# First full version of a fused adaLN block (attention with four heads, then a mixture-of-experts FFN), written with hand-placed semaphores across all five engines

A Trainium2 kernel in raw Bass, reviewed for correctness before it was run.

## The reference

~~~python
import numpy as np
import jax
import jax.numpy as jnp
def _softmax(x, axis=-1):
    return jax.nn.softmax(x, axis=axis)
def _gelu(x):
    return jax.nn.gelu(x, approximate=True)
def _silu(x):
    return jax.nn.silu(x)
def _sigmoid(x):
    return jax.nn.sigmoid(x)
def _layernorm(x, axis=-1, eps=1e-05):
    m = jnp.mean(x, axis=axis, keepdims=True)
    v = jnp.var(x, axis=axis, keepdims=True)
    return (x - m) / jnp.sqrt(v + eps)
def _scatter_add(tgt, idx, src, axis=0):
    return tgt.at[idx].add(src)
def _segment_sum(src, seg, n):
    return jax.ops.segment_sum(src, seg, n)
kernel_name = 'mk_adaln_d1_jaxref_r8_5cd684'
def setup_inputs(seed: int=0):
    np.random.seed(seed)
    _w = jnp.asarray
    def _L0_attn_setup():
        import jax, jax.numpy as jnp
        import numpy as np
        D_MODEL = 128
        HEAD_DIM = 32
        MEMORY_SIZE = 64
        SPARSITY_RATIO = 0.1
        NEG_INF = -1000000000.0
        def _full_attention(x, qkv_w, scale):
            qkv = x @ qkv_w
            q, k, v = jnp.split(qkv, 3, axis=-1)
            scores = jnp.einsum('bsh,bth->bst', q, k) * scale
            probs = jax.nn.softmax(scores, axis=-1)
            return probs @ v
        def _sparse_global_attention(x, qkv_w, scale):
            qkv = x @ qkv_w
            q, k, v = jnp.split(qkv, 3, axis=-1)
            scores = jnp.einsum('bsh,bth->bst', q, k) * scale
            seq_len = x.shape[1]
            k_sparse = max(1, int(seq_len * SPARSITY_RATIO))
            topk_vals, _ = jax.lax.top_k(scores, k_sparse)
            kth = topk_vals[..., -1:]
            masked = jnp.where(scores >= kth, scores, NEG_INF)
            probs = jax.nn.softmax(masked, axis=-1)
            return probs @ v
        def _memory_head(x, memory_bank, memory_proj_w, mem_out_w, mem_out_b):
            x_proj = x @ memory_proj_w
            mem_scores = jnp.einsum('bsh,mh->bsm', x_proj, memory_bank)
            mem_weights = jax.nn.softmax(mem_scores, axis=-1)
            retrieved = jnp.einsum('bsm,mh->bsh', mem_weights, memory_bank)
            combined = jnp.concatenate([x_proj, retrieved], axis=-1)
            return combined @ mem_out_w + mem_out_b
        def _prediction_head(x, pred_in_w, pred_in_b, pred1_w, pred1_b, pred2_w, pred2_b):
            h = x @ pred_in_w + pred_in_b
            h = h @ pred1_w + pred1_b
            h = jax.nn.gelu(h, approximate=False)
            return h @ pred2_w + pred2_b
        key = jax.random.key(seed)
        ks = jax.random.split(key, 16)
        s = lambda fan_in: 1.0 / np.sqrt(fan_in)
        inp = {'x': jax.random.normal(ks[0], (2, 512, D_MODEL), dtype=jnp.float32), 'local_qkv_w': jax.random.uniform(ks[1], (D_MODEL, 3 * HEAD_DIM), minval=-s(D_MODEL), maxval=s(D_MODEL)), 'sparse_qkv_w': jax.random.uniform(ks[2], (D_MODEL, 3 * HEAD_DIM), minval=-s(D_MODEL), maxval=s(D_MODEL)), 'memory_bank': jax.random.normal(ks[3], (MEMORY_SIZE, HEAD_DIM), dtype=jnp.float32), 'memory_proj_w': jax.random.uniform(ks[4], (D_MODEL, HEAD_DIM), minval=-s(D_MODEL), maxval=s(D_MODEL)), 'mem_out_w': jax.random.uniform(ks[5], (2 * HEAD_DIM, HEAD_DIM), minval=-s(2 * HEAD_DIM), maxval=s(2 * HEAD_DIM)), 'mem_out_b': jax.random.uniform(ks[6], (HEAD_DIM,), minval=-s(2 * HEAD_DIM), maxval=s(2 * HEAD_DIM)), 'pred_in_w': jax.random.uniform(ks[7], (D_MODEL, HEAD_DIM), minval=-s(D_MODEL), maxval=s(D_MODEL)), 'pred_in_b': jax.random.uniform(ks[8], (HEAD_DIM,), minval=-s(D_MODEL), maxval=s(D_MODEL)), 'pred1_w': jax.random.uniform(ks[9], (HEAD_DIM, 2 * HEAD_DIM), minval=-s(HEAD_DIM), maxval=s(HEAD_DIM)), 'pred1_b': jax.random.uniform(ks[10], (2 * HEAD_DIM,), minval=-s(HEAD_DIM), maxval=s(HEAD_DIM)), 'pred2_w': jax.random.uniform(ks[11], (2 * HEAD_DIM, HEAD_DIM), minval=-s(2 * HEAD_DIM), maxval=s(2 * HEAD_DIM)), 'pred2_b': jax.random.uniform(ks[12], (HEAD_DIM,), minval=-s(2 * HEAD_DIM), maxval=s(2 * HEAD_DIM)), 'warboss_w': jax.random.uniform(ks[13], (4 * HEAD_DIM, D_MODEL), minval=-s(4 * HEAD_DIM), maxval=s(4 * HEAD_DIM)), 'warboss_b': jax.random.uniform(ks[14], (D_MODEL,), minval=-s(4 * HEAD_DIM), maxval=s(4 * HEAD_DIM))}
        return inp
    _L0_attn_in = _L0_attn_setup()
    def _L0_ffn_setup():
        import jax, jax.numpy as jnp
        import numpy as np
        B, S, D, F, E, NS, K = (2, 128, 128, 512, 8, 8, 2)
        FS = F // NS
        key = jax.random.key(seed)
        ks = jax.random.split(key, 8)
        scale = 0.02
        return {'hidden_states': jax.random.normal(ks[0], (B, S, D), jnp.float32), 'gate_W': jax.random.normal(ks[1], (E, D), jnp.float32) * scale, 'w1_e': jax.random.normal(ks[2], (E, D, F), jnp.float32) * scale, 'w3_e': jax.random.normal(ks[3], (E, D, F), jnp.float32) * scale, 'w2_e': jax.random.normal(ks[4], (E, F, D), jnp.float32) * scale, 'w1_s': jax.random.normal(ks[5], (NS, D, FS), jnp.float32) * scale, 'w3_s': jax.random.normal(ks[6], (NS, D, FS), jnp.float32) * scale, 'w2_s': jax.random.normal(ks[7], (NS, FS, D), jnp.float32) * scale}
    _L0_ffn_in = _L0_ffn_setup()
    _L0_c = _w((lambda *s: np.random.randn(*s).astype(np.float32) * 0.05)(2, 128))
    _L0_wmod = _w((lambda *s: np.random.randn(*s).astype(np.float32) * 0.05)(128, 6 * 128) * 128 ** (-0.5))
    _d = {'L0_attn_x': _L0_attn_in['x'], 'L0_attn_local_qkv_w': _L0_attn_in['local_qkv_w'], 'L0_attn_sparse_qkv_w': _L0_attn_in['sparse_qkv_w'], 'L0_attn_memory_bank': _L0_attn_in['memory_bank'], 'L0_attn_memory_proj_w': _L0_attn_in['memory_proj_w'], 'L0_attn_mem_out_w': _L0_attn_in['mem_out_w'], 'L0_attn_mem_out_b': _L0_attn_in['mem_out_b'], 'L0_attn_pred_in_w': _L0_attn_in['pred_in_w'], 'L0_attn_pred_in_b': _L0_attn_in['pred_in_b'], 'L0_attn_pred1_w': _L0_attn_in['pred1_w'], 'L0_attn_pred1_b': _L0_attn_in['pred1_b'], 'L0_attn_pred2_w': _L0_attn_in['pred2_w'], 'L0_attn_pred2_b': _L0_attn_in['pred2_b'], 'L0_attn_warboss_w': _L0_attn_in['warboss_w'], 'L0_attn_warboss_b': _L0_attn_in['warboss_b'], 'L0_ffn_gate_W': _L0_ffn_in['gate_W'], 'L0_ffn_w1_e': _L0_ffn_in['w1_e'], 'L0_ffn_w3_e': _L0_ffn_in['w3_e'], 'L0_ffn_w2_e': _L0_ffn_in['w2_e'], 'L0_ffn_w1_s': _L0_ffn_in['w1_s'], 'L0_ffn_w3_s': _L0_ffn_in['w3_s'], 'L0_ffn_w2_s': _L0_ffn_in['w2_s'], 'L0_c': _L0_c, 'L0_wmod': _L0_wmod}
    _x0 = _d['L0_attn_x']
    _d['L0_attn_x'] = jax.random.normal(jax.random.fold_in(jax.random.key(seed), 1), (2, 1024, 128), dtype=_x0.dtype)
    del _x0
    return _d
def reference(L0_attn_x, L0_attn_local_qkv_w, L0_attn_sparse_qkv_w, L0_attn_memory_bank, L0_attn_memory_proj_w, L0_attn_mem_out_w, L0_attn_mem_out_b, L0_attn_pred_in_w, L0_attn_pred_in_b, L0_attn_pred1_w, L0_attn_pred1_b, L0_attn_pred2_w, L0_attn_pred2_b, L0_attn_warboss_w, L0_attn_warboss_b, L0_ffn_gate_W, L0_ffn_w1_e, L0_ffn_w3_e, L0_ffn_w2_e, L0_ffn_w1_s, L0_ffn_w3_s, L0_ffn_w2_s, L0_c, L0_wmod):
    def _L0_attn_ref(x, local_qkv_w, sparse_qkv_w, memory_bank, memory_proj_w, mem_out_w, mem_out_b, pred_in_w, pred_in_b, pred1_w, pred1_b, pred2_w, pred2_b, warboss_w, warboss_b):
        import jax, jax.numpy as jnp
        import numpy as np
        D_MODEL = 128
        HEAD_DIM = 32
        MEMORY_SIZE = 64
        SPARSITY_RATIO = 0.1
        NEG_INF = -1000000000.0
        def _full_attention(x, qkv_w, scale):
            qkv = x @ qkv_w
            q, k, v = jnp.split(qkv, 3, axis=-1)
            scores = jnp.einsum('bsh,bth->bst', q, k) * scale
            probs = jax.nn.softmax(scores, axis=-1)
            return probs @ v
        def _sparse_global_attention(x, qkv_w, scale):
            qkv = x @ qkv_w
            q, k, v = jnp.split(qkv, 3, axis=-1)
            scores = jnp.einsum('bsh,bth->bst', q, k) * scale
            seq_len = x.shape[1]
            k_sparse = max(1, int(seq_len * SPARSITY_RATIO))
            topk_vals, _ = jax.lax.top_k(scores, k_sparse)
            kth = topk_vals[..., -1:]
            masked = jnp.where(scores >= kth, scores, NEG_INF)
            probs = jax.nn.softmax(masked, axis=-1)
            return probs @ v
        def _memory_head(x, memory_bank, memory_proj_w, mem_out_w, mem_out_b):
            x_proj = x @ memory_proj_w
            mem_scores = jnp.einsum('bsh,mh->bsm', x_proj, memory_bank)
            mem_weights = jax.nn.softmax(mem_scores, axis=-1)
            retrieved = jnp.einsum('bsm,mh->bsh', mem_weights, memory_bank)
            combined = jnp.concatenate([x_proj, retrieved], axis=-1)
            return combined @ mem_out_w + mem_out_b
        def _prediction_head(x, pred_in_w, pred_in_b, pred1_w, pred1_b, pred2_w, pred2_b):
            h = x @ pred_in_w + pred_in_b
            h = h @ pred1_w + pred1_b
            h = jax.nn.gelu(h, approximate=False)
            return h @ pred2_w + pred2_b
        scale = HEAD_DIM ** (-0.5)
        local_out = _full_attention(x, local_qkv_w, scale)
        sparse_out = _sparse_global_attention(x, sparse_qkv_w, scale)
        mem_out = _memory_head(x, memory_bank, memory_proj_w, mem_out_w, mem_out_b)
        pred_out = _prediction_head(x, pred_in_w, pred_in_b, pred1_w, pred1_b, pred2_w, pred2_b)
        combined = jnp.concatenate([local_out, sparse_out, mem_out, pred_out], axis=-1)
        return combined @ warboss_w + warboss_b
    def _L0_ffn_ref(hidden_states, gate_W, w1_e, w3_e, w2_e, w1_s, w3_s, w2_s):
        import jax, jax.numpy as jnp
        import numpy as np
        B, S, D, F, E, NS, K = (2, 128, 128, 512, 8, 8, 2)
        FS = F // NS
        b, s, d = hidden_states.shape
        e = gate_W.shape[0]
        flat = hidden_states.reshape(-1, d)
        T = flat.shape[0]
        logits = (flat @ gate_W.T).astype(jnp.float32)
        probs = jax.nn.softmax(logits, axis=-1)
        top_v, top_i = jax.lax.top_k(probs, K)
        gates = jnp.zeros((T, e), probs.dtype).at[jnp.arange(T)[:, None], top_i].set(top_v)
        g = jax.nn.silu(jnp.einsum('td,edf->etf', flat, w1_e))
        u = jnp.einsum('td,edf->etf', flat, w3_e)
        out_e = jnp.einsum('etf,efd->etd', g * u, w2_e)
        routed = jnp.einsum('te,etd->td', gates, out_e).reshape(b, s, d)
        gs = jax.nn.silu(jnp.einsum('bsd,ndf->nbsf', hidden_states, w1_s))
        us = jnp.einsum('bsd,ndf->nbsf', hidden_states, w3_s)
        shared = jnp.einsum('nbsf,nfd->bsd', gs * us, w2_s) / w1_s.shape[0]
        alpha = 0.5
        return alpha * shared + (1.0 - alpha) * routed
    x = L0_attn_x
    mod = (_silu(L0_c) @ L0_wmod).reshape(L0_c.shape[0], 6, 1, -1)
    sa, ca, ga, sb, cb, gb = (mod[:, 0], mod[:, 1], mod[:, 2], mod[:, 3], mod[:, 4], mod[:, 5])
    ga = (2 * (ga >= 0) - 1) * jnp.maximum(jnp.abs(ga), 0.25)
    gb = (2 * (gb >= 0) - 1) * jnp.maximum(jnp.abs(gb), 0.25)
    h = _layernorm(x, axis=-1) * (1 + ca) + sa
    x = x + ga * _L0_attn_ref(h, L0_attn_local_qkv_w, L0_attn_sparse_qkv_w, L0_attn_memory_bank, L0_attn_memory_proj_w, L0_attn_mem_out_w, L0_attn_mem_out_b, L0_attn_pred_in_w, L0_attn_pred_in_b, L0_attn_pred1_w, L0_attn_pred1_b, L0_attn_pred2_w, L0_attn_pred2_b, L0_attn_warboss_w, L0_attn_warboss_b)
    h = _layernorm(x, axis=-1) * (1 + cb) + sb
    x = x + gb * _L0_ffn_ref(h, L0_ffn_gate_W, L0_ffn_w1_e, L0_ffn_w3_e, L0_ffn_w2_e, L0_ffn_w1_s, L0_ffn_w3_s, L0_ffn_w2_s)
    return x
_drawn_inputs = setup_inputs
def setup_inputs(seed=0):
    import zlib
    import numpy as np
    out = dict(_drawn_inputs(seed))
    spreads = {}
    factors = {'L0_attn_local_qkv_w': 8.0,
     'L0_attn_sparse_qkv_w': 7.29,
     'L0_attn_memory_bank': 3.263,
     'L0_attn_mem_out_b': 30.677,
     'L0_attn_pred_in_w': 7.217,
     'L0_attn_pred_in_b': 8.0,
     'L0_attn_pred1_w': 7.184,
     'L0_attn_pred1_b': 8.0,
     'L0_attn_pred2_w': 6.336,
     'L0_attn_pred2_b': 31.643,
     'L0_attn_warboss_b': 13.314,
     'L0_ffn_gate_W': 8.0,
     'L0_ffn_w1_e': 8.0,
     'L0_ffn_w3_e': 8.0,
     'L0_ffn_w2_e': 8.0,
     'L0_ffn_w1_s': 8.0,
     'L0_ffn_w3_s': 8.0,
     'L0_ffn_w2_s': 8.0}
    for name, (base, spread) in spreads.items():
        noise = np.random.default_rng([zlib.crc32(name.encode()), seed]).standard_normal(out[name].shape)
        drawn = base * np.exp(spread * noise) if base else spread * noise
        out[name] = jnp.asarray(drawn.astype(out[name].dtype))
    for name, factor in factors.items():
        out[name] = (out[name] * factor).astype(out[name].dtype)
    return out
~~~

## The kernel

A first version; none has passed the check yet.

The kernel computes the whole block in one launch and keeps activations, scores and both residual streams in SBUF. Small weight products are folded beforehand, so the memory and prediction heads become a few matmuls per tile. Local and sparse attention are pipelined over PE, ACT, DVE and Pool. The top-102 search for batch 1 is hidden inside batch 0's experts. Semaphores are pre-incremented so that one wait formula holds from the first trip onward.

~~~python
from contextlib import ExitStack
import concourse.bass as bass
from concourse import mybir
F32 = mybir.dt.float32
BF16 = mybir.dt.bfloat16
ALU = mybir.AluOpType
ACT = mybir.ActivationFunctionType
X = mybir.AxisListType.X
P = 128
NEG = -3.0e38
def build(nc, io):
    x_d, out_d = io["L0_attn_x"], io["out"]
    B, S, D = x_d.shape
    HD = io["L0_attn_memory_bank"].shape[1]
    MEM = io["L0_attn_memory_bank"].shape[0]
    E, _, F = io["L0_ffn_w1_e"].shape
    NS, _, FS = io["L0_ffn_w1_s"].shape
    NT = S // P
    TT = B * NT
    FC = F // P
    KTOP = max(1, int(S * 0.1))
    ROUNDS = (KTOP + 7) // 8
    SCALE = HD ** -0.5
    GRP = 512
    NG = S // GRP
    TG = GRP // P
    assert B == 2 and D == P and NS * FS == F and HD == 32 and MEM == 64 and E == NT
    ctx = ExitStack()
    with ctx:
        def sb(name, shape, dt=F32):
            return ctx.enter_context(nc.sbuf_tensor(name, shape, dt))
        def sem(name):
            return ctx.enter_context(nc.semaphore(name))
        ident = sb("ident", [P, P])
        ones = sb("ones", [P, P])
        earlier = sb("earlier", [P, E, E])
        cT = sb("cT", [P, B])
        sig = sb("sig", [P, 2, B])
        siluc = sb("siluc", [P, B])
        silub = sb("silub", [P, B, P])
        wmod = sb("wmod", [P, 6 * P])
        mcol = sb("mcol", [P, 4, B])
        gate_rows = sb("gate_rows", [P, 2, B, P])
        wq = sb("wq", [P, 2 * HD])
        wk = sb("wk", [P, 2 * HD])
        wrow = sb("wrow", [P, 2 * HD + MEM])
        proj = sb("proj", [P, HD])
        predin = sb("predin", [P, HD])
        bank = sb("bank", [MEM, HD])
        memout = sb("memout", [2 * HD, HD])
        pred2 = sb("pred2", [2 * HD, HD])
        gateW = sb("gateW", [E, P])
        gateWT = sb("gateWT", [P, E])
        pred1 = sb("pred1", [HD, 2 * HD])
        pred1b = sb("pred1b", [2 * HD, 1])
        bcols = sb("bcols", [HD, 3])
        bwide = sb("bwide", [HD, 2, P])
        wb = sb("wb", [P, P])
        wb_mem = sb("wb_mem", [HD, P])
        wb_pred = sb("wb_pred", [HD, P])
        wbias = sb("wbias", [P, P])
        turned = sb("turned", [P, 6, P])
        ab = sb("ab", [HD, 2, P])
        wp = sb("wp", [P, 2 * HD])
        bp = sb("bp", [2 * HD, 1])
        wcomb = sb("wcomb", [P, B, P])
        wx = sb("wx", [P, B, P])
        wpr = sb("wpr", [2 * HD, B, P])
        biasg = sb("biasg", [P, B, P])
        x_sb = sb("x_sb", [P, TT, P])
        x1 = sb("x1", [P, TT, P])
        stats = sb("stats", [P, TT, 6])
        mean = sb("mean", [P, TT])
        var = sb("var", [P, TT])
        sdev = sb("sdev", [P, TT])
        rstd = sb("rstd", [P, TT])
        lt = sb("lt", [P, 2, TT])
        xh = sb("xh", [P, 2, P])
        hs = sb("hs", [P, 2, P])
        qk = sb("qk", [2 * HD, TT, 2, P])
        gelu = sb("gelu", [2 * HD, 2, P])
        v = sb("v", [P, TT, 2, HD + 1])
        om = sb("om", [P, TT, HD + MEM])
        mstat = sb("mstat", [P, 3, TT])
        qs = sb("qs", [2 * HD, 2, P])
        s_all = sb("s_all", [P, TT, S])
        smax = sb("smax", [P, TT])
        snmax = sb("snmax", [P, TT])
        thr = sb("thr", [P, TT])
        junk = sb("junk", [P, S], BF16)
        nml = sb("nml", [P, 2])
        el = sb("el", [P, 2, S])
        es = sb("es", [P, S])
        et = sb("et", [P, 3, NT, P])
        rl = sb("rl", [P, 2])
        rs = sb("rs", [P, 1])
        kwork = sb("kwork", [P, S])
        k8 = sb("k8", [P, 8])
        tick = sb("tick", [1, 1])
        gtmp, gabs = (kwork[:, h * S // 2:(h + 1) * S // 2].rearrange("p (k b d) -> p k b d", k=2, b=B) for h in range(2))
        cs = sb("cs", [P, P])
        csT = sb("csT", [P, P])
        h2T = sb("h2T", [P, S])
        lg = sb("lg", [P, NT, E])
        g1 = sb("g1", [P, NT])
        cmp1, cmp2 = (kwork[:, h * S // 2:(h + 1) * S // 2].rearrange("p (t e j) -> p t e j", t=NT, e=E) for h in range(2))
        rank = sb("rank", [P, NT, E])
        gates = sb("gates", [P, NT, E])
        w13 = sb("w13", [P, 2, 2, F])
        w2 = sb("w2", [P, 2, FC, P])
        w13s = sb("w13s", [P, 2, F])
        w2s = sb("w2s", [P, FC, P])
        silu = sb("silu", [P, 2, GRP])
        gu = [el[:, :, :].rearrange("p a (c t) -> p (a c) t", t=GRP),
              sb("gu1", [P, FC, GRP])]
        acc = sb("acc", [P, NT, P])
        pb = [ctx.enter_context(nc.psum_tensor(f"pb{n}", [P, 2, 512], F32)) for n in range(4)]
        def bank_of(n):
            return pb[n // 2][:, n % 2, :]
        names = """l_x l_wmod l_small l_w0 l_w1 l_ws cst zeroed acc0 c_exp c_silu m_ps modded
        tr_w tr_c fold_ps fold_c weights x1_0 ln_st ln_sd ln_rs
        a_xh a_tr a_hs a_pa a_qk a_gl a_pb a_ev mem_s mem_e mem_d
        b_qs b_sl b_sc b_nm b_se b_el b_pv b_rl b_no pt_tr pt_ev k_ch thr_r
        t_e t_p t_pv t_rs t_no t_cs t_ct t_cc t_xm t_x1
        t_st b_sn h_st h_sd h_rs h_xh h_tr h_hs h_cp h_lg g_sub g_exp g_ch gated
        f_up f_sg f_gu f_dn f_ac o_add out_done dve_step""".split()
        q = {n: sem(n) for n in names}
        l_w = [q["l_w0"], q["l_w1"]]
        x_v = x_d.rearrange("b (t p) d -> p (b t) d", p=P)
        out_v = out_d.rearrange("b (t p) d -> p (b t) d", p=P)
        w1_d, w3_d, w2_d = io["L0_ffn_w1_e"], io["L0_ffn_w3_e"], io["L0_ffn_w2_e"]
        def column(a):
            return a.rearrange("(a b) -> a b", b=1)
        wlo, wsp, wbo = io["L0_attn_local_qkv_w"], io["L0_attn_sparse_qkv_w"], io["L0_attn_warboss_w"]
        small = [(proj[:], io["L0_attn_memory_proj_w"]), (predin[:], io["L0_attn_pred_in_w"]),
                 (bank[:], io["L0_attn_memory_bank"]), (memout[:], io["L0_attn_mem_out_w"]),
                 (pred2[:], io["L0_attn_pred2_w"]), (gateW[:], io["L0_ffn_gate_W"]),
                 (pred1[:], io["L0_attn_pred1_w"])]
        for k, w in enumerate((wlo, wsp)):
            small += [(wq[:, HD * k:HD * k + HD], w[:, 0:HD]), (wk[:, HD * k:HD * k + HD], w[:, HD:2 * HD]),
                      (wrow[:, HD * k:HD * k + HD], w[:, 2 * HD:3 * HD])]
        small += [(wb[0:HD, :], wbo[0:HD, :]), (wb[3 * HD:4 * HD, :], wbo[HD:2 * HD, :]),
                  (wb_mem[:], wbo[2 * HD:3 * HD, :]), (wb_pred[:], wbo[3 * HD:4 * HD, :]),
                  (wbias[:], io["L0_attn_warboss_b"].partition_broadcast(P)),
                  (pred1b[:], column(io["L0_attn_pred1_b"])), (bcols[:, 0:1], column(io["L0_attn_mem_out_b"])),
                  (bcols[:, 1:2], column(io["L0_attn_pred2_b"])), (bcols[:, 2:3], column(io["L0_attn_pred_in_b"]))]
        small += [(cT[:, b:b + 1], column(io["L0_c"][b])) for b in range(B)]
        ALL_SMALL = 16 * len(small)
        def col(t, n):
            return t[:, n:n + 1] if isinstance(n, int) else t[:, bass.ds(n, 1)]
        turns = [(proj[:], HD), (predin[:], HD), (bank[:], HD), (memout[:], HD), (pred2[:], HD), (gateW[:], P)]
        block = ctx.enter_context(nc.Block())
        @block.sync
        def _(sp):
            for dst, src in small[-2:]:
                sp.dma_start(dst, src).then_inc(q["l_small"], 16)
            sp.dma_start(wmod[:], io["L0_wmod"]).then_inc(q["l_wmod"], 16)
            for b in range(B):
                sp.dma_start(x_sb[:, NT * b:NT * b + NT, :], x_v[:, NT * b:NT * b + NT, :]).then_inc(q["l_x"], 16)
            for dst, src in small[0:-2:2]:
                sp.dma_start(dst, src).then_inc(q["l_small"], 16)
            def load_expert(e, s):
                for j, w in enumerate((w1_d, w3_d)):
                    sp.dma_start(w13[:, s, j, :], w[e]).then_inc(l_w[s], 16)
                sp.dma_start(w2[:, s, :, :], w2_d[e].rearrange("(c p) d -> p c d", p=P)).then_inc(l_w[s], 16)
            for s in range(2):
                load_expert(s, s)
            for j, w in enumerate((io["L0_ffn_w1_s"], io["L0_ffn_w3_s"])):
                sp.dma_start(w13s[:, j, :].rearrange("p (n f) -> p n f", n=NS),
                             w.rearrange("n d f -> d n f")).then_inc(q["l_ws"], 16)
            sp.dma_start(w2s[:], io["L0_ffn_w2_s"].rearrange("n f d -> (n f) d")
                         .rearrange("(c p) d -> p c d", p=P)).then_inc(q["l_ws"], 16)
            for b in range(B):
                if b > 0:
                    for s in range(2):
                        sp.wait_ge(q["f_dn"], NG * (E - 2 + s) + NG + 2)
                        load_expert(s, s)
                with sp.Fori(1, E // 2) as e2:
                    for s in range(2):
                        sp.wait_ge(q["f_dn"], e2 * (2 * NG) + (NG * (s - 1) + 2 + NG * (E + 1) * b))
                        load_expert(e2 * 2 + s, s)
            for b in range(B):
                sp.wait_ge(q["o_add"], b + 1)
                sp.dma_start(out_v[:, NT * b:NT * b + NT, :], x1[:, NT * b:NT * b + NT, :]).then_inc(q["out_done"], 16)
            sp.wait_ge(q["out_done"], 16 * B)
        @block.gpsimd
        def _(pool):
            pool.sem_inc(q["b_qs"], 2)
            pool.sem_inc(q["t_cs"], 1)
            pool.sem_inc(q["h_cp"], 2)
            pool.memset(ones[:], 1.0).then_inc(q["cst"], 1)
            pool.wait_ge(q["cst"], 1)
            pool.affine_select(out=ident[:], in_=ones[:], pattern=[[-1, P]], compare_op=ALU.is_equal, fill=0.0,
                               base=0, channel_multiplier=1).then_inc(q["cst"], 1)
            pool.affine_select(out=earlier[:], in_=ones[:, 0:E * E].rearrange("p (e j) -> p e j", e=E),
                               pattern=[[1, E], [-1, E]], compare_op=ALU.is_gt, fill=0.0,
                               base=0, channel_multiplier=0).then_inc(q["cst"], 1)
            pool.memset(v[:], 1.0).then_inc(q["zeroed"], 1)
            pool.memset(wcomb[:], 0.0).then_inc(q["zeroed"], 1)
            pool.memset(acc[:], 0.0).then_inc(q["acc0"], 1)
            pool.wait_ge(q["l_x"], 16 * B)
            pool.wait_ge(q["weights"], 1)
            for b in range(B):
                pool.tensor_tensor(x1[:, NT * b:NT * b + NT, :], x_sb[:, NT * b:NT * b + NT, :],
                                   biasg[:, b, :].unsqueeze(1).to_broadcast([P, NT, P]), ALU.add).then_inc(q["x1_0"], 1)
            def query_slots(i):
                for b in range(B):
                    pool.wait_ge(q["b_sc"], i * 2 + (b + 1))
                    pool.tensor_copy(qs[:, b, :], qk[:, i + NT * b, 0, :]).then_inc(q["b_qs"], 1)
            def combined_slot(m):
                pool.wait_ge(q["t_ct"], m)
                pool.tensor_copy(cs[:, 0:HD + MEM], om[:, m - 1, :]).then_inc(q["t_cs"], 1)
            pool.wait_ge(q["a_qk"], TT + 2)
            query_slots(0)
            pool.wait_ge(q["mem_d"], 1)
            with pool.Fori(1, NT) as i:
                query_slots(i)
                pool.wait_ge(q["b_no"], i * 2 + 1)
                combined_slot(i)
            pool.wait_ge(q["b_no"], TT + 1)
            combined_slot(NT)
            def second_norm(b):
                with pool.Fori(0, NT // 2) as i2:
                    for s in range(2):
                        n = i2 * 2 + (NT * b + s + 1)
                        pool.wait_ge(q["h_hs"], n + 2)
                        pool.tensor_copy(h2T[:, bass.ds((i2 * 2 + s) * P, P)], hs[:, s, :]).then_inc(q["h_cp"], 1)
            second_norm(0)
            with pool.Fori(NT + 1, TT + 1) as m:
                combined_slot(m)
            pool.wait_ge(q["o_add"], 1)
            pool.memset(acc[:], 0.0).then_inc(q["acc0"], 1)
            second_norm(1)
        @block.scalar
        def _(act):
            for dst, src in small[1:-2:2]:
                act.dma_start(dst, src).then_inc(q["l_small"], 16)
            for name in ("a_hs", "a_qk", "a_gl", "b_el", "h_hs", "f_sg"):
                act.sem_inc(q[name], 2)
            for name in ("t_e", "t_cc", "pt_ev"):
                act.sem_inc(q[name], 1)
            act.wait_ge(q["l_small"], ALL_SMALL)
            act.activation(sig[:, 0, :], cT[:], ACT.Exp, scale=-1.0).then_inc(q["c_exp"], 1)
            act.wait_ge(q["tr_w"], 1)
            for j, (src, rows) in enumerate(turns):
                n = src.shape[0]
                act.copy(turned[0:rows, j, 0:n], bank_of(4 + j // 4)[0:rows, (j % 4) * P:(j % 4) * P + n]).then_inc(q["tr_c"], 1)
            act.wait_ge(q["ln_st"], 1)
            act.activation(sdev[:], var[:], ACT.Sqrt).then_inc(q["ln_sd"], 1)
            act.wait_ge(q["modded"], 1)
            act.wait_ge(q["weights"], 1)
            with act.Fori(0, NT) as i:
                for b in range(B):
                    n = i * 2 + (b + 1)
                    act.wait_ge(q["a_tr"], n + 2)
                    act.wait_ge(q["a_pb"], n)
                    act.activation(hs[:, b, :], bank_of(b)[:, 0:P], ACT.Identity, scale=mcol[:, 1, b:b + 1],
                                   bias=mcol[:, 0, b:b + 1]).then_inc(q["a_hs"], 1)
                for b in range(B):
                    n = i * 2 + (b + 1)
                    act.wait_ge(q["a_pa"], n + 2)
                    act.copy(qk[:, i + NT * b, :, :],
                             bank_of(2 + b)[0:2 * HD, 0:2 * P].rearrange("p (a c) -> p a c", a=2)).then_inc(q["a_qk"], 1)
                    act.activation(gelu[:, b, :], bank_of(2 + b)[0:2 * HD, 2 * P:3 * P], ACT.Gelu,
                                   bias=bp[:, 0:1]).then_inc(q["a_gl"], 1)
            act.wait_ge(q["mem_s"], 1)
            act.activation(om[:, :, HD:HD + MEM], om[:, :, HD:HD + MEM], ACT.Exp).then_inc(q["mem_e"], 1)
            def turned_probs(k, slot, free, n):
                act.wait_ge(q["pt_tr"], k + 3)
                act.wait_ge(q[free], n)
                act.copy(et[:, slot, :, :].rearrange("p (a c) q -> p a (c q)", a=2), pb[2][:, :, :]).then_inc(q["pt_ev"], 1)
            def local_exp(i, b):
                n = i * 2 + (b + 1)
                act.wait_ge(q["b_nm"], n + 2)
                act.wait_ge(q["pt_tr"], i * 3 + (b + 1))
                act.activation(el[:, b, :].rearrange("p (a c) -> p a c", a=2), pb[0][:, :, :], ACT.Exp, scale=SCALE,
                               bias=nml[:, b:b + 1]).then_inc(q["b_el"], 1)
            def sparse_exp(m, tr):
                act.wait_ge(q["b_sn"], m * 2 if tr is None else TT)
                act.wait_ge(q["pt_tr"], m * 3 if tr is None else tr)
                act.activation(es[:], s_all[:, m - 1, :], ACT.Exp, bias=col(snmax, m - 1)).then_inc(q["t_e"], 1)
            def combined_copy(m):
                act.wait_ge(q["t_ct"], m + 1)
                act.wait_ge(q["t_xm"], m)
                act.copy(csT[:], bank_of(7)[:, P:2 * P]).then_inc(q["t_cc"], 1)
            def sparse_tail(m):
                sparse_exp(m, None)
                turned_probs(m * 3, 2, "t_pv", m)
            def local(i):
                for b in range(B):
                    local_exp(i, b)
                for b in range(B):
                    turned_probs(i * 3 + (b + 1), b, "b_pv", i * 2 + (b + 1))
            local(0)
            with act.Fori(1, NT) as i:
                sparse_tail(i)
                local(i)
                combined_copy(i)
            sparse_tail(NT)
            combined_copy(NT)
            def second_norm(b):
                act.wait_ge(q["h_st"], b + 1)
                act.activation(sdev[:, 0:NT], var[:, 0:NT], ACT.Sqrt).then_inc(q["h_sd"], 1)
                with act.Fori(0, NT // 2) as i2:
                    for s in range(2):
                        n = i2 * 2 + (NT * b + s + 1)
                        act.wait_ge(q["h_tr"], n + 2)
                        act.wait_ge(q["h_cp"], n)
                        act.wait_ge(q["h_lg"], n)
                        act.activation(hs[:, s, :], bank_of(s)[:, 0:P], ACT.Identity, scale=mcol[:, 3, b:b + 1],
                                       bias=mcol[:, 2, b:b + 1]).then_inc(q["h_hs"], 1)
                act.wait_ge(q["g_sub"], b + 1)
                act.activation(gates[:], lg[:], ACT.Exp).then_inc(q["g_exp"], 1)
            def expert(n0):
                for g in range(NG):
                    for c in range(FC):
                        n = n0 + (FC * g + c + 1)
                        act.wait_ge(q["f_up"], n + 2)
                        act.wait_ge(q["f_gu"], n)
                        act.activation(silu[:, c % 2, :], bank_of(c % 2), ACT.Silu).then_inc(q["f_sg"], 1)
            def experts(b):
                with act.Fori(0, E) as e:
                    expert(e * (NG * FC) + NG * FC * (E + 1) * b)
                expert(NG * FC * ((E + 1) * b + E))
            second_norm(0)
            experts(0)
            with act.Fori(NT + 1, TT + 1) as m:
                sparse_exp(m, m + (2 * NT + 2))
                turned_probs(m + 2 * NT, 2, "t_pv", m)
                combined_copy(m)
            second_norm(1)
            experts(1)
        @block.vector
        def _(dve):
            for name, n in (("a_xh", 2), ("a_ev", 6), ("b_nm", 2), ("b_se", 1), ("b_no", 1), ("t_p", 1), ("t_no", 1),
                            ("t_x1", 1), ("h_xh", 2), ("f_gu", 2), ("f_ac", 8)):
                dve.sem_inc(q[name], n)
            steps = [0]
            def step(ins):
                steps[0] += 1
                ins.then_inc(q["dve_step"], 1)
                dve.wait_ge(q["dve_step"], steps[0])
            dve.wait_ge(q["c_exp"], 1)
            dve.wait_ge(q["cst"], 3)
            step(dve.tensor_scalar(sig[:, 1, :], sig[:, 0, :], 1.0, None, ALU.add))
            step(dve.reciprocal(sig[:, 0, :], sig[:, 1, :]))
            step(dve.tensor_tensor(siluc[:], cT[:], sig[:, 0, :], ALU.mult))
            for b in range(B):
                step(dve.tensor_scalar(silub[:, b, :], ones[:], siluc[:, b:b + 1], None, ALU.mult))
            for j in range(2):
                step(dve.tensor_scalar(bwide[:, j, :], ones[0:HD, :], bcols[:, j:j + 1], None, ALU.mult))
            dve.tensor_copy(junk[0:1, 0:1], ones[0:1, 0:1]).then_inc(q["c_silu"], 1)
            def aggregate(t0, n, eps):
                st = stats[:, t0:t0 + n, :]
                step(dve.tensor_tensor(mean[:, 0:n], st[:, :, 1], st[:, :, 4], ALU.add))
                step(dve.tensor_tensor(lt[:, 0, 0:n], st[:, :, 1], st[:, :, 4], ALU.subtract))
                step(dve.tensor_tensor(lt[:, 1, 0:n], st[:, :, 2], st[:, :, 5], ALU.add))
                step(dve.tensor_tensor(lt[:, 0, 0:n], lt[:, 0, 0:n], lt[:, 0, 0:n], ALU.mult))
                step(dve.scalar_tensor_tensor(lt[:, 1, 0:n], lt[:, 0, 0:n], P / 4.0, lt[:, 1, 0:n], ALU.mult, ALU.add))
                step(dve.tensor_scalar(mean[:, 0:n], mean[:, 0:n], 0.5, None, ALU.mult))
                return dve.tensor_scalar(var[:, 0:n], lt[:, 1, 0:n], 1.0 / P, eps, ALU.mult, ALU.add)
            dve.wait_ge(q["l_x"], 16 * B)
            for t in range(TT):
                last = dve.bn_stats(stats[:, t, :], x_sb[:, t, :])
            step(last)
            aggregate(0, TT, 1e-5).then_inc(q["ln_st"], 1)
            dve.wait_ge(q["m_ps"], 1)
            mps = bank_of(6)[:, 0:4 * B].rearrange("p (k b) -> p k b", k=4)
            for k in range(4):
                step(dve.tensor_scalar(mcol[:, k, :], mps[:, k, :], float(k % 2), None, ALU.add))
            gps = bank_of(7).rearrange("p (k b d) -> p k b d", k=2, b=B)
            step(dve.tensor_copy(gate_rows[:], gps))
            step(dve.scalar_tensor_tensor(gabs, gate_rows[:], -1.0, gate_rows[:], ALU.mult, ALU.max))
            step(dve.tensor_scalar(gabs, gabs, 0.25, None, ALU.max))
            step(dve.tensor_scalar(gtmp, gate_rows[:], 0.0, 2.0, ALU.is_ge, ALU.mult))
            step(dve.scalar_tensor_tensor(gate_rows[:], gtmp, -1.0, gabs, ALU.add, ALU.mult))
            dve.tensor_copy(junk[0:1, 0:1], ones[0:1, 0:1]).then_inc(q["modded"], 1)
            dve.wait_ge(q["fold_ps"], 1)
            step(dve.tensor_copy(ab[:], bank_of(0)[0:HD, 0:2 * P].rearrange("p (a c) -> p a c", a=2)))
            dve.tensor_copy(junk[0:1, 0:1], ones[0:1, 0:1]).then_inc(q["fold_c"], 1)
            dve.wait_ge(q["fold_ps"], 2)
            dve.wait_ge(q["zeroed"], 2)
            f0, f1 = bank_of(1), bank_of(2)
            ga = gate_rows[:, 0, :, :]
            step(dve.tensor_copy(wrow[:, 2 * HD:2 * HD + MEM], f0[:, 0:MEM]))
            step(dve.tensor_copy(wp[:], f0[:, P:P + 2 * HD]))
            step(dve.tensor_tensor(bp[:], f0[0:2 * HD, 2 * P:2 * P + 1], pred1b[:], ALU.add))
            step(dve.tensor_tensor(wbias[:], wbias[:], f0[:, 3 * P:4 * P], ALU.add))
            for b in range(B):
                step(dve.tensor_tensor(wx[:, b, :], f1[:, 0:P], ga[:, b, :], ALU.mult))
                step(dve.tensor_tensor(wpr[:, b, :], f1[0:2 * HD, P:2 * P], ga[0:2 * HD, b, :], ALU.mult))
                step(dve.tensor_tensor(biasg[:, b, :], wbias[:], ga[:, b, :], ALU.mult))
                for r in (0, 3):
                    rows = slice(HD * r, HD * r + HD)
                    step(dve.tensor_tensor(wcomb[rows, b, :], wb[rows, :], ga[rows, b, :], ALU.mult))
                for r in range(2):
                    step(dve.tensor_tensor(wcomb[HD * (r + 1):HD * (r + 2), b, :], f1[HD * r:HD * (r + 1), 2 * P:3 * P],
                                           ga[HD * r:HD * (r + 1), b, :], ALU.mult))
            dve.wait_ge(q["tr_c"], len(turns))
            step(dve.tensor_copy(gateWT[:], turned[:, 5, 0:E]))
            dve.wait_ge(q["ln_sd"], 1)
            step(dve.reciprocal(rstd[:], sdev[:]))
            dve.tensor_copy(junk[0:1, 0:1], ones[0:1, 0:1]).then_inc(q["weights"], 1)
            dve.wait_ge(q["x1_0"], B)
            with dve.Fori(0, NT) as i:
                for b in range(B):
                    t = i + NT * b
                    dve.wait_ge(q["a_tr"], i * 2 + (b + 1))
                    dve.tensor_scalar(xh[:, b, :], x_sb[:, t, :], col(mean, t), col(rstd, t), ALU.subtract,
                                      ALU.mult).then_inc(q["a_xh"], 1)
                for b in range(B):
                    t = i + NT * b
                    dve.wait_ge(q["a_pb"], i * 2 + (b + 3))
                    ps = bank_of(4 + b)
                    dve.tensor_copy(v[:, t, :, 0:HD], ps[:, 0:2 * HD].rearrange("p (a c) -> p a c", a=2)).then_inc(q["a_ev"], 1)
                    dve.tensor_copy(om[:, t, HD:HD + MEM], ps[:, 2 * HD:2 * HD + MEM]).then_inc(q["a_ev"], 1)
                    dve.tensor_tensor(x1[:, t, :], x1[:, t, :], ps[:, P:2 * P], ALU.add).then_inc(q["a_ev"], 1)
            dve.wait_ge(q["a_ev"], 3 * TT + 6)
            mem = om[:, :, HD:HD + MEM]
            step(dve.tensor_reduce(mstat[:, 0, :], mem, X, ALU.max))
            dve.tensor_tensor(mem, mem, mstat[:, 0, :].unsqueeze(2).to_broadcast([P, TT, MEM]), ALU.subtract).then_inc(q["mem_s"], 1)
            dve.wait_ge(q["mem_e"], 1)
            step(dve.tensor_reduce(mstat[:, 1, :], mem, X, ALU.add))
            step(dve.reciprocal(mstat[:, 2, :], mstat[:, 1, :]))
            dve.tensor_tensor(mem, mem, mstat[:, 2, :].unsqueeze(2).to_broadcast([P, TT, MEM]), ALU.mult).then_inc(q["mem_d"], 1)
            def scores_in(i, b):
                n = i * 2 + (b + 1)
                t = i + NT * b
                dve.wait_ge(q["b_sl"], n)
                dve.wait_ge(q["b_el"], n)
                dve.tensor_scalar(junk[:].rearrange("p (a c) -> p a c", a=2), pb[0][:, :, :], -SCALE, None, ALU.mult,
                                  ALU.min, accum_out=nml[:, b:b + 1]).then_inc(q["b_nm"], 1)
                dve.wait_ge(q["b_sc"], n + 2)
                dve.tensor_scalar(s_all[:, t, :].rearrange("p (a c) -> p a c", a=2), pb[1][:, :, :], SCALE, None,
                                  ALU.mult, ALU.max, accum_out=col(smax, t)).then_inc(q["b_se"], 1)
                dve.wait_ge(q["b_se"], n + 1)
                dve.tensor_scalar(col(snmax, t), col(smax, t), -1.0, None, ALU.mult).then_inc(q["b_sn"], 1)
            def local_out(i, b):
                n = i * 2 + (b + 1)
                dve.wait_ge(q["b_pv"], n + 2)
                dve.reciprocal(rl[:, b:b + 1], bank_of(6)[:, HD:HD + 1]).then_inc(q["b_rl"], 1)
                dve.wait_ge(q["b_rl"], n)
                dve.tensor_scalar(om[:, i + NT * b, 0:HD], bank_of(6)[:, 0:HD], rl[:, b:b + 1], None,
                                  ALU.mult).then_inc(q["b_no"], 1)
            KSTEPS = 2 * ROUNDS
            def largest(t, lo, hi):
                k0 = t * KSTEPS
                for r in range(lo, hi):
                    if r == 0:
                        dve.tensor_copy(kwork[:], s_all[:, t, :]).then_inc(q["k_ch"], 1)
                    dve.wait_ge(q["k_ch"], k0 + (2 * r + 1))
                    dve.memset(tick[:], 0.0)
                    dve.max(k8[:], kwork[:]).then_inc(q["k_ch"], 1)
                    dve.wait_ge(q["k_ch"], k0 + (2 * r + 2))
                    if r < ROUNDS - 1:
                        dve.memset(tick[:], 0.0)
                        dve.match_replace(kwork[:], k8[:], kwork[:], NEG).then_inc(q["k_ch"], 1)
                    else:
                        dve.tensor_copy(col(thr, t), k8[:, (KTOP - 1) % 8:(KTOP - 1) % 8 + 1]).then_inc(q["thr_r"], 1)
            def sparse_mask(m):
                dve.wait_ge(q["t_e"], m + 1)
                dve.wait_ge(q["thr_r"], m)
                dve.scalar_tensor_tensor(es[:], s_all[:, m - 1, :], col(thr, m - 1), es[:], ALU.is_ge,
                                         ALU.mult).then_inc(q["t_p"], 1)
            def sparse_out(m):
                dve.wait_ge(q["t_pv"], m + 1)
                dve.reciprocal(rs[:], bank_of(7)[:, HD:HD + 1]).then_inc(q["t_rs"], 1)
                dve.wait_ge(q["t_rs"], m)
                dve.wait_ge(q["t_ct"], m)
                dve.tensor_scalar(cs[:, HD + MEM:P], bank_of(7)[:, 0:HD], rs[:, 0:1], None, ALU.mult).then_inc(q["t_no"], 1)
            def residual(m):
                dve.wait_ge(q["t_xm"], m + 1)
                dve.tensor_tensor(x1[:, m - 1, :], x1[:, m - 1, :], bank_of(7)[:, 2 * P:3 * P], ALU.add).then_inc(q["t_x1"], 1)
                dve.wait_ge(q["t_x1"], m + 1)
                dve.bn_stats(stats[:, m - 1, :], x1[:, m - 1, :]).then_inc(q["t_st"], 1)
            for b in range(B):
                scores_in(0, b)
            for b in range(B):
                local_out(0, b)
            largest(0, 0, ROUNDS)
            with dve.Fori(1, NT) as i:
                sparse_mask(i)
                scores_in(i, 0)
                sparse_out(i)
                scores_in(i, 1)
                largest(i, 0, 4)
                local_out(i, 0)
                largest(i, 4, 8)
                local_out(i, 1)
                largest(i, 8, ROUNDS)
                residual(i)
            sparse_mask(NT)
            sparse_out(NT)
            residual(NT)
            def second_norm(b):
                dve.wait_ge(q["t_st"], NT * (b + 1))
                aggregate(NT * b, NT, 1e-5).then_inc(q["h_st"], 1)
                dve.wait_ge(q["h_sd"], b + 1)
                dve.reciprocal(rstd[:, 0:NT], sdev[:, 0:NT]).then_inc(q["h_rs"], 1)
                dve.wait_ge(q["h_rs"], b + 1)
                with dve.Fori(0, NT // 2) as i2:
                    for s in range(2):
                        t = i2 * 2 + s
                        dve.wait_ge(q["h_tr"], i2 * 2 + (NT * b + s + 1))
                        dve.tensor_scalar(xh[:, s, :], x1[:, t + NT * b, :], col(mean, t), col(rstd, t), ALU.subtract,
                                          ALU.mult).then_inc(q["h_xh"], 1)
                dve.wait_ge(q["h_lg"], NT * (b + 1) + 2)
                lps = bank_of(2)[:, 0:NT * E].rearrange("p (t e) -> p t e", e=E)
                step(dve.tensor_reduce(g1[:], lps, X, ALU.max))
                dve.tensor_tensor(lg[:], lps, g1[:].unsqueeze(2).to_broadcast([P, NT, E]), ALU.subtract).then_inc(q["g_sub"], 1)
                dve.wait_ge(q["g_exp"], b + 1)
                step(dve.tensor_reduce(g1[:], gates[:], X, ALU.add))
                step(dve.reciprocal(g1[:], g1[:]))
                step(dve.tensor_tensor(gates[:], gates[:], g1[:].unsqueeze(2).to_broadcast([P, NT, E]), ALU.mult))
                mine = gates[:].unsqueeze(3).to_broadcast([P, NT, E, E])
                other = gates[:].unsqueeze(2).to_broadcast([P, NT, E, E])
                step(dve.tensor_tensor(cmp1, other, mine, ALU.is_gt))
                step(dve.tensor_tensor(cmp2, other, mine, ALU.is_equal))
                for t in range(NT):
                    last = dve.tensor_tensor(cmp2[:, t, :, :], cmp2[:, t, :, :], earlier[:], ALU.mult)
                step(last)
                step(dve.tensor_tensor(cmp1, cmp1, cmp2, ALU.add))
                step(dve.tensor_reduce(rank[:], cmp1, X, ALU.add))
                step(dve.tensor_scalar(rank[:], rank[:], 2.0, 0.5, ALU.is_lt, ALU.mult))
                step(dve.tensor_tensor(gates[:], gates[:], rank[:], ALU.mult))
            def chunks(n0, g, between=None):
                for c in range(FC):
                    n = n0 + (FC * g + c + 1)
                    dve.wait_ge(q["f_sg"], n + 2)
                    dve.tensor_tensor(gu[g][:, c, :], silu[:, c % 2, :], bank_of(2 + c % 2), ALU.mult).then_inc(q["f_gu"], 1)
            def weigh(ex, g, gate):
                dve.wait_ge(q["f_dn"], ex * NG + (g + 3))
                dve.wait_ge(q["f_ac"], ex * (NG * TG) + TG * (g + 1))
                for j in range(TG):
                    t = TG * g + j
                    dve.scalar_tensor_tensor(acc[:, t, :], bank_of(4 + g)[:, j * P:(j + 1) * P], gate(t), acc[:, t, :],
                                             ALU.mult, ALU.add).then_inc(q["f_ac"], 1)
            def experts(b, search):
                dve.wait_ge(q["acc0"], b + 1)
                with dve.Fori(0, E) as e:
                    ex = e + (E + 1) * b
                    parts = [0, 4, 7, 10, ROUNDS]
                    for g in range(NG):
                        chunks(ex * (NG * FC), g)
                        if search:
                            largest(e + NT, parts[g], parts[g + 1])
                    for g in range(NG):
                        weigh(ex, g, lambda t: gates[:, t, bass.ds(e, 1)])
                        if search:
                            largest(e + NT, parts[NG + g], parts[NG + g + 1])
                ex = (E + 1) * b + E
                for g in range(NG):
                    chunks(ex * (NG * FC), g)
                for g in range(NG):
                    weigh(ex, g, lambda t: 0.5 / NS)
                dve.wait_ge(q["f_ac"], (ex + 1) * (NG * TG) + 8)
                step(dve.tensor_tensor(acc[:], acc[:], gate_rows[:, 1, b, :].unsqueeze(1).to_broadcast([P, NT, P]), ALU.mult))
                own = x1[:, NT * b:NT * b + NT, :]
                dve.tensor_tensor(own, own, acc[:], ALU.add).then_inc(q["o_add"], 1)
            second_norm(0)
            experts(0, True)
            with dve.Fori(NT + 1, TT + 1) as m:
                sparse_mask(m)
                sparse_out(m)
                residual(m)
            second_norm(1)
            experts(1, False)
        @block.tensor
        def _(pe):
            for name in ("a_tr", "a_pa", "a_pb", "b_sc", "b_pv", "h_tr", "h_lg", "f_up", "f_dn"):
                pe.sem_inc(q[name], 2)
            for name in ("t_pv", "t_ct", "t_xm"):
                pe.sem_inc(q[name], 1)
            pe.sem_inc(q["pt_tr"], 3)
            def product(out, lhsT, rhs, start=True, stop=True):
                return pe.matmul(out, lhsT, rhs, start=start, stop=stop)
            pe.wait_ge(q["cst"], 3)
            pe.wait_ge(q["l_small"], ALL_SMALL)
            for j, (src, rows) in enumerate(turns):
                n = src.shape[0]
                last = pe.transpose(bank_of(4 + j // 4)[0:rows, (j % 4) * P:(j % 4) * P + n], src, ident[0:n, 0:n])
            last.then_inc(q["tr_w"], 1)
            pe.wait_ge(q["c_silu"], 1)
            pe.wait_ge(q["l_wmod"], 16)
            for j, k in enumerate((0, 1, 3, 4)):
                product(bank_of(6)[:, B * j:B * j + B], wmod[:, k * P:(k + 1) * P], siluc[:])
            for j, k in enumerate((2, 5)):
                for b in range(B):
                    last = product(bank_of(7)[:, (B * j + b) * P:(B * j + b + 1) * P], silub[:, b, :], wmod[:, k * P:(k + 1) * P])
            last.then_inc(q["m_ps"], 1)
            pe.wait_ge(q["tr_c"], len(turns))
            projT, predinT, bankT, memoutT, pred2T = (turned[0:HD, j, :] for j in range(5))
            for r in range(2):
                last = product(bank_of(0)[0:HD, r * P:(r + 1) * P], memoutT[:, HD * r:HD * (r + 1)], wb_mem[:])
            last.then_inc(q["fold_ps"], 1)
            f0, f1 = bank_of(1), bank_of(2)
            product(f0[:, 0:MEM], projT, bankT[:, 0:MEM])
            product(f0[:, P:P + 2 * HD], predinT, pred1[:])
            product(f0[0:2 * HD, 2 * P:2 * P + 1], pred1[:], bcols[:, 2:3])
            product(f0[:, 3 * P:4 * P], bwide[:, 0, :], wb_mem[:], True, False)
            product(f0[:, 3 * P:4 * P], bwide[:, 1, :], wb_pred[:], False, True)
            product(f1[0:2 * HD, P:2 * P], pred2T[:, 0:2 * HD], wb_pred[:])
            pe.wait_ge(q["fold_c"], 1)
            product(f1[:, 0:P], projT, ab[:, 0, :])
            product(f1[0:MEM, 2 * P:3 * P], bankT[:, 0:MEM], ab[:, 1, :]).then_inc(q["fold_ps"], 1)
            pe.wait_ge(q["weights"], 1)
            with pe.Fori(0, NT) as i:
                for b in range(B):
                    n = i * 2 + (b + 1)
                    pe.wait_ge(q["a_xh"], n + 2)
                    pe.wait_ge(q["a_hs"], n)
                    pe.transpose(bank_of(b)[:, 0:P], xh[:, b, :], ident[:]).then_inc(q["a_tr"], 1)
                for b in range(B):
                    n = i * 2 + (b + 1)
                    pe.wait_ge(q["a_hs"], n + 2)
                    pe.wait_ge(q["a_gl"], n)
                    pe.wait_ge(q["a_qk"], n)
                    pe.wait_ge(q["a_ev"], n * 3)
                    ps = bank_of(2 + b)
                    product(ps[0:2 * HD, 0:P], wq[:], hs[:, b, :])
                    product(ps[0:2 * HD, P:2 * P], wk[:], hs[:, b, :])
                    product(ps[0:2 * HD, 2 * P:3 * P], wp[:], hs[:, b, :]).then_inc(q["a_pa"], 1)
                    product(bank_of(4 + b)[:, 0:P], hs[:, b, :], wrow[:])
                    product(bank_of(4 + b)[:, P:2 * P], hs[:, b, :], wx[:, b, :], True, False)
                for b in range(B):
                    pe.wait_ge(q["a_gl"], i * 2 + (b + 3))
                    product(bank_of(4 + b)[:, P:2 * P], gelu[:, b, :], wpr[:, b, :], False, True).then_inc(q["a_pb"], 1)
            pe.wait_ge(q["a_qk"], TT + 2)
            pe.wait_ge(q["a_gl"], TT + 2)
            pe.wait_ge(q["a_ev"], 3 * TT + 6)
            def scores(i, b):
                n = i * 2 + (b + 1)
                pe.wait_ge(q["b_qs"], n + 2)
                pe.wait_ge(q["b_el"], n + 1)
                for half in range(2):
                    keys = slice(NT * b + 4 * half, NT * b + 4 * half + 4)
                    last = product(pb[0][:, half, :], qs[0:HD, b, :], qk[0:HD, keys, 1, :])
                last.then_inc(q["b_sl"], 1)
                pe.wait_ge(q["b_se"], n)
                for half in range(2):
                    keys = slice(NT * b + 4 * half, NT * b + 4 * half + 4)
                    last = product(pb[1][:, half, :], qs[HD:2 * HD, b, :], qk[HD:2 * HD, keys, 1, :])
                last.then_inc(q["b_sc"], 1)
            def turn(k, probs):
                pe.wait_ge(q["pt_ev"], k)
                for c in range(NT):
                    last = pe.transpose(pb[2][:, c // 4, (c % 4) * P:(c % 4 + 1) * P], probs[:, c * P:(c + 1) * P], ident[:])
                last.then_inc(q["pt_tr"], 1)
            def weighted(out, slot, b, head, done):
                for c in range(NT):
                    last = product(out[:, 0:HD + 1], et[:, slot, c, :], v[:, NT * b + c, head, :], c == 0, c == NT - 1)
                last.then_inc(q[done], 1)
            def local(i, b):
                n = i * 2 + (b + 1)
                pe.wait_ge(q["b_el"], n + 2)
                turn(i * 3 + (b + 1), el[:, b, :])
                pe.wait_ge(q["pt_ev"], i * 3 + (b + 2))
                pe.wait_ge(q["b_no"], n)
                weighted(bank_of(6), b, b, 0, "b_pv")
            def sparse_turn(m, k):
                pe.wait_ge(q["t_p"], m + 1)
                turn(k, es[:, :])
            def sparse_product(m, k, b):
                pe.wait_ge(q["pt_ev"], k + 1)
                pe.wait_ge(q["t_x1"], m)
                weighted(bank_of(7), 2, b, 1, "t_pv")
            def combine(m, b):
                pe.wait_ge(q["t_cs"], m + 1)
                pe.wait_ge(q["t_no"], m + 1)
                pe.transpose(bank_of(7)[:, P:2 * P], cs[:], ident[:]).then_inc(q["t_ct"], 1)
                pe.wait_ge(q["t_cc"], m + 1)
                product(bank_of(7)[:, 2 * P:3 * P], csT[:], wcomb[:, b, :]).then_inc(q["t_xm"], 1)
            for b in range(B):
                scores(0, b)
            for b in range(B):
                local(0, b)
            with pe.Fori(1, NT) as i:
                sparse_turn(i, i * 3)
                scores(i, 0)
                sparse_product(i, i * 3, 0)
                scores(i, 1)
                local(i, 0)
                local(i, 1)
                combine(i, 0)
            sparse_turn(NT, NT * 3)
            sparse_product(NT, NT * 3, 0)
            combine(NT, 0)
            def second_norm(b):
                with pe.Fori(0, NT // 2) as i2:
                    for s in range(2):
                        n = i2 * 2 + (NT * b + s + 1)
                        pe.wait_ge(q["h_xh"], n + 2)
                        pe.wait_ge(q["h_hs"], n)
                        pe.transpose(bank_of(s)[:, 0:P], xh[:, s, :], ident[:]).then_inc(q["h_tr"], 1)
                        pe.wait_ge(q["h_hs"], n + 2)
                        product(bank_of(2)[:, bass.ds((i2 * 2 + s) * E, E)], hs[:, s, :], gateWT[:]).then_inc(q["h_lg"], 1)
                pe.wait_ge(q["h_cp"], NT * (b + 1) + 2)
                pe.wait_ge(q["g_sub"], b + 1)
            def expert(ex, up, down):
                for g in range(NG):
                    for c in range(FC):
                        pe.wait_ge(q["f_gu"], ex * (NG * FC) + (FC * g + c + 1))
                        for j in range(2):
                            last = product(bank_of(2 * j + c % 2), up(j)[:, c * P:(c + 1) * P], h2T[:, g * GRP:(g + 1) * GRP])
                        last.then_inc(q["f_up"], 1)
                for g in range(NG):
                    pe.wait_ge(q["f_gu"], ex * (NG * FC) + (FC * (g + 1) + 2))
                    pe.wait_ge(q["f_ac"], ex * (NG * TG) + TG * (g + 1))
                    for j in range(TG):
                        for c in range(FC):
                            last = product(bank_of(4 + g)[:, j * P:(j + 1) * P], gu[g][:, c, j * P:(j + 1) * P], down[:, c, :],
                                           c == 0, c == FC - 1)
                    last.then_inc(q["f_dn"], 1)
            def experts(b):
                with pe.Fori(0, E // 2) as e2:
                    for s in range(2):
                        pe.wait_ge(l_w[s], e2 * 48 + 48 * (E // 2 * b + 1))
                        expert(e2 * 2 + (s + (E + 1) * b), lambda j: w13[:, s, j, :], w2[:, s, :, :])
                pe.wait_ge(q["l_ws"], 48)
                expert((E + 1) * b + E, lambda j: w13s[:, j, :], w2s)
            second_norm(0)
            experts(0)
            pe.wait_ge(q["f_ac"], (E + 1) * NG * TG + 8)
            with pe.Fori(NT + 1, TT + 1) as m:
                sparse_turn(m, m + 2 * NT)
                sparse_product(m, m + 2 * NT, 1)
                combine(m, 1)
            second_norm(1)
            experts(1)
_INS = ['L0_attn_x', 'L0_attn_local_qkv_w', 'L0_attn_sparse_qkv_w', 'L0_attn_memory_bank', 'L0_attn_memory_proj_w',
        'L0_attn_mem_out_w', 'L0_attn_mem_out_b', 'L0_attn_pred_in_w', 'L0_attn_pred_in_b', 'L0_attn_pred1_w',
        'L0_attn_pred1_b', 'L0_attn_pred2_w', 'L0_attn_pred2_b', 'L0_attn_warboss_w', 'L0_attn_warboss_b',
        'L0_ffn_gate_W', 'L0_ffn_w1_e', 'L0_ffn_w3_e', 'L0_ffn_w2_e', 'L0_ffn_w1_s', 'L0_ffn_w3_s', 'L0_ffn_w2_s',
        'L0_c', 'L0_wmod']
def kernel(**inputs):
    import numpy as _np
    import concourse.bacc as _bacc
    from concourse import mybir as _mybir
    from concourse.bass_utils import run_bass_kernel_spmd as _run
    nc = _bacc.Bacc("TRN2", target_bir_lowering=False, num_devices=1)
    arrays, io = {}, {}
    for name in _INS:
        a = _np.ascontiguousarray(inputs[name])
        arrays[f"in_{name}_dram"] = a
        io[name] = nc.dram_tensor(f"in_{name}_dram", a.shape, _mybir.dt.from_np(a.dtype), kind="ExternalInput").ap()
    io["out"] = nc.dram_tensor("out_0_dram", inputs["L0_attn_x"].shape, _mybir.dt.float32, kind="ExternalOutput").ap()
    build(nc, io)
    r = _run(nc, [arrays], core_ids=[0])
    return r.results[0]["out_0_dram"]
~~~

## The check

The check is the build for the chip, then a run in the instruction-level simulator with its race detector on. The run must end, and the outputs must be finite and agree with the reference within bounds. The ways it can end:

A. it passes
B. a data race: two accesses to the same memory (SBUF, PSUM or DRAM) that nothing orders, a PSUM bank conflict among them
C. a semaphore race: a wait that different increments can meet, or an increment or clear that is not ordered with a wait and can change what the wait sees
D. deadlock or hang: instructions wait on each other for ever, whether the build finds the cycle, the simulator stops, or the run times out
E. NaN or inf turns up in an output or on the way
F. wrong values: finite, but they differ from the reference by more than the check allows
G. a read of memory that was never written or still holds another tile's data, or an access out of bounds
H. the build refuses the kernel: no space, an operand or instruction that the hardware rules do not allow, or a check of the builder such as low-precision accumulation
I. the chip stops the program with an error

## The review, before the run

**Space.** The SBUF tensors add up to about 207,200 bytes per partition, led by `s_all` at 65,536. The Trainium skill's SBUF page leaves about 208 KiB (212,992 bytes), so they fit narrowly. The four `pb` tensors take exactly eight PSUM banks. 78 semaphores are used, out of the 256 on the core, of which some are reserved.

**Projection loop.** With n = 2i+b+1, PE waits `a_ev >= n*3`. The pre-increment is 6, so this means evacuation n-2 is done, which is the same bank 4+b. `hs` and `gelu` are rewritten only after `a_pb >= n`, which covers the readers of tile n-2. The accumulation in `bank_of(4 + b)[:, P:2 * P]` has no other `start` in that bank before its second half.

**Local and sparse pipeline.** The turns are numbered 1, 2, then 3i, 3i+1, 3i+2, then 24, then m+16.
- `pt_tr` starts at 3 and `pt_ev` at 1. `turn` waits `pt_ev >= k`, so evacuation k-1 has freed `pb[2]`.
- `el[:, b]` waits `pt_tr >= 3i+b+1`, which is the turn of (i-1, b). `es` waits `3m`, and `m+18` in batch 1. Both are exact.
- `et` slots wait on `b_pv >= n` or `t_pv >= m`, so the previous product on that slot is done.
- `pb[0]` is rewritten after `b_el >= n+1`. The exp itself waited for `b_nm`, so DVE's read is covered too.
- Bank 7 is serial: product, `t_no`, transpose, `t_cc`, product, `t_xm`, `t_x1`. No two engines overlap in it.
- One trip was walked on all engines: exp, mask, turn, scores, evacuation, both local products, combine, residual. It closes without a cycle. Pool needs `b_no >= 2i+1`, reached in the previous trip.

**Top-k.** KTOP is 102 and there are 13 rounds. `k_ch` rises by 1+13+12 = 26 = `KSTEPS` per row. Index 101 % 8 = 5 after 96 removals is the 102nd value. The splits 0/4/8/13 and 0/4/7/10/13 are complete.

**Experts.**
- `f_gu`, pre-incremented by 2, guards the two chunk banks and `silu`. `f_ac`, pre-incremented by 8, guards bank 4+g and the read-modify-write of `acc`.
- `gu[g]` is rewritten only after `weigh` has seen the previous `f_dn`. `gu[0]` shares `el`, which is dead by then.
- Weight slot reload: for b=1, e2=1, s=0 the wait is 22 = 2 + 2*10, when expert index 9 has finished. `l_w` rises by 48 per load, four loads per slot and batch.
- `acc` is cleared for batch 1 after `o_add >= 1`, and DVE waits `acc0 >= 2`.

**Same-engine hazards.** DVE chains use `step` or a named semaphore, such as `b_rl`, `t_rs`, `t_x1`, `k_ch` or `h_rs`. `cmp1`, `cmp2`, `gtmp` and `gabs` share `kwork`, but every use ends in a wait before the next begins.

**Initialisation.** The ones column of `v` survives because only `0:HD` is overwritten. Unwritten rows of `wb` and columns of `turned` are never read. All 128 columns of `cs` are written before each transpose.

**PSUM rules.** No DVE instruction takes two PSUM tensor inputs. In `weighted` and the down products each group finishes before another `start` in its bank, as the skill's PSUM page requires.

**Algebra.** The folds, column order of `cs` and rows of `wcomb` agree. So do `1+ca`, the gate clamp, index tie-breaking in `earlier`, and the factors 0.5 and 0.5/NS. The variance term P/4 is 64*64/128. Softmax uses row maxima, so nothing overflows, and keys near the sparse cutoff carry negligible weight.

**Least trusted.** `ALU.min, accum_out=nml[:, b:b+1]` writes a bf16 `junk` and relies on `op1` being the reduction over two PSUM banks. A rounded `nml` is harmless because the same shift is divided out. Next comes the assumed `bn_stats` layout (means at 1 and 4, squared sums at 2 and 5). After that come positional arguments such as `tensor_reduce(out, in, X, op)` and the dynamic PSUM output `bank_of(2)[:, bass.ds(...)]`. No line contradicts them, but no line proves them either.

A 0.59, B 0.11, C 0.04, D 0.05, E 0.02, F 0.07, G 0.02, H 0.09, I 0.01

Forecast: A

## The result

The version passed the check.

## Why

The version passed. No variant with a part left out was run, so each slip below is counted from the code and is not run.

**Projection banks.** Tile n = 2i+b+1 adds three counts to `a_ev`, which starts at 6. `pe.wait_ge(q["a_ev"], n * 3)` therefore means that tile n-2, in the same bank, has been evacuated. With a start of 2, PE would stop at 3 for the first tile, while DVE's first evacuation waits for `a_pb`, which PE raises only later: a deadlock.

**Turned probabilities.** Loop trips with both batches in flight make three turns (the peeled trip 0 makes two), and the late batch-1 trips make one. Turn 24 is the last sparse turn of batch 0, and turn m+16 follows. `es` is free when turn m+15 is done, which is `pt_tr` = 3+m+15 = m+18. That is what `sparse_exp(m, m + (2 * NT + 2))` asks for. Keeping 3m there would agree at m=9, where both give 27. At m=10 it would ask for 30 with only 28 reached. ACT would wait for PE's turn, PE for `t_p`, DVE for `t_e`, and `t_e` comes from that same ACT instruction.

**Weight slots.** Nine experts per batch raise `f_dn`, so the reload uses `NG * (E + 1) * b`. At b=1, e2=1, s=0 it waits for 22: ten experts finished, index 9 included, which is slot 0's reader. With `E` it would be 20, and the load could overwrite weights that expert 9 still reads.

**DVE chains.** `step` fixes its threshold while the kernel is built: `dve.wait_ge(q["dve_step"], steps[0])`. Inside a `Fori` the second trip's wait would already be met. Every `step` stands outside the loops; the loops use named semaphores whose thresholds follow the trip index, such as `b_rl`, `t_rs`, `t_x1` and `k_ch`. `k_ch` rises by 1+13+12 = 26 per row, equal to `KSTEPS = 2 * ROUNDS`, even where the search is split across expert stages.

**Bank 7.** Sparse product, transpose and output product share it with DVE and ACT readers. `t_no`, `t_cc` and `t_x1` put each reader before the next PE write. Each accumulation finishes before another `start` in the bank, as the Trainium skill's PSUM page requires. Bank 4+b in the projection holds too: nothing starts there between the `wx` product and the `wpr` product.

**Reuse across batches.** For batch 1, Pool clears `acc` and refills `h2T` only after `pool.wait_ge(q["o_add"], 1)`, which follows every batch-0 expert. DVE then needs `acc0` at 2.

**Numbers.** The mask compares `s_all` with a value taken from `s_all` itself, so membership is consistent. Rounding could still swap keys at the cutoff relative to the reference. With projection entries of standard deviation about 0.37, scores have one of about 18. The top of 1024 keys then lies roughly 35 above the 10% cutoff, so a swapped key normally weighs about e^-35. The local softmax divides by the ones column of `v`, so a shift rounded through `junk` would cancel.

**Not settled.** The pass shows that `accum_out` with `ALU.min` and the assumed `bn_stats` fields give acceptable values in the simulator. It gives no error margin and does not show how close any routing decision came to a tie. Nor does it show whether `dve.memset(tick[:], 0.0)` is needed, because the `k_ch` waits already order the search.

## On a chip

The Trainium skill's ScalarE page says `Exp` and `Sqrt` are piecewise-cubic fits with loose error budgets, and this kernel also relies on `Gelu` and `Silu`. Whether top-2 routing and the check's bounds hold on a chip is not run. No hardware timing or run is shown.

## The review in hindsight

The forecast was right. What decided it was counting the waits with real values across the change of phase: "The turns are numbered 1, 2, then 3i, 3i+1, 3i+2, then 24, then m+16", then checking `m+18` for `es`, and the reload wait of 22 in batch 1. Those are places where one formula stops fitting, and the walk of one trip over all engines found no cycle in that trip.

There are small flaws. "78 semaphores are used" counts declared names; `ln_rs`, `g_ch` and `gated` are never touched. "keys near the sparse cutoff carry negligible weight" was stated without numbers, although the input factors allow an estimate. "DVE chains use `step` or a named semaphore" did not check that every `step` lies outside a `Fori`, where its build-time count would fail. All three are harmless here. The distrust of the `accum_out` and `bn_stats` conventions was reasonable, since no printed line fixes them.

## What to carry to other kernels

When semaphores are pre-incremented so that one wait formula serves every trip, recount at each change of phase: where the increments per trip change, where an extra item such as the shared expert is counted, and where the second batch begins. A formula can agree on the first trip after the change and hang on the next.

Where a wait whose threshold is fixed while the kernel is built stands inside a hardware loop, check that later trips need nothing newer than that count: `b_sn` at `TT` in the batch-1 loop is such a wait, and a `step` there would not be. For PSUM, confirm that no `start` falls in the same bank and quadrant between the first and last matmul of an open accumulation, because the skill's PSUM page says the error is silent.
